# A change to a kernel

A Trainium2 kernel in Tile. Each change is traced through the code before it is run; then its result is given, and at the end why.

## The inputs

From the reference program:

~~~python
kernel_name = 'mk_conv_seq_d2_conv_nchw128_3aed2b'
~~~

The reference program's inputs, by name, type and shape:

~~~text
x: float32 [32, 128, 56, 56]
L0_conv_dw_kernel: float32 [128, 1, 7, 7]
L0_conv_dw_bias: float32 [128]
L0_conv_ln_gamma: float32 [128]
L0_conv_ln_beta: float32 [128]
L0_conv_Wg: float32 [128, 8]
L0_conv_bg: float32 [8]
L0_conv_W1: float32 [8, 128, 512]
L0_conv_b1: float32 [8, 512]
L0_conv_W2: float32 [8, 512, 128]
L0_conv_b2: float32 [8, 128]
L0_conv_layer_scale: float32 [128, 1, 1]
L1_conv_cv1_w: float32 [128, 128]
L1_conv_cv1_b: float32 [128]
L1_conv_dw_w: float32 [128, 1, 3, 3]
L1_conv_bn_g: float32 [128]
L1_conv_bn_b: float32 [128]
L1_conv_bn_m: float32 [128]
L1_conv_bn_v: float32 [128]
L1_conv_ln_g: float32 [128]
L1_conv_ln_b: float32 [128]
L1_conv_in_proj_w: float32 [512, 128]
L1_conv_conv1d_w: float32 [256, 1, 4]
L1_conv_conv1d_b: float32 [256]
L1_conv_x_proj_w: float32 [40, 256]
L1_conv_dt_proj_w: float32 [256, 8]
L1_conv_dt_proj_b: float32 [256]
L1_conv_A_log: float32 [256, 16]
L1_conv_D: float32 [256]
L1_conv_out_proj_w: float32 [128, 256]
L1_conv_cv2_w: float32 [128, 256]
L1_conv_cv2_b: float32 [128]
~~~

## The kernel

This version passes the check below. Parts that the changes do not touch are left out, as marked.

~~~python
import concourse.bass as bass
import concourse.tile as tile
from concourse import mybir
from concourse.masks import make_identity
F32 = mybir.dt.float32
I32 = mybir.dt.int32
AF = mybir.ActivationFunctionType
ALU = mybir.AluOpType
AX = mybir.AxisListType
PSUM = bass.MemoryType.PSUM
DRAM = bass.MemoryType.DRAM
C = 128
RW = C + 2
HW = 56
L = HW * HW
TT = 112
TPI = L // TT
E = 8
FF = 512
KF = FF // 128
GT = 4
DI = 256
DS = 16
DR = 8
DC = 4
XR = DR + 2 * DS
SB = 2
NQ1 = 7
ROWS1 = HW // NQ1
CH1 = L // NQ1
TPC1 = CH1 // TT
POOL_C = (1, 3, 10, 12, 14)
NB0 = 4
def tile_kernel(tc: tile.TileContext, a: dict, out: bass.AP):
    nc = tc.nc
    N = a["x"].shape[0]
    T = N * L
    CAP = int(1.25 * T / E)
    ZR = E * CAP
    COLS = N * TPI
    assert CAP % TT == 0
    x_d = a["x"].rearrange("n c h w -> n c (h w)")
    out_d = out.rearrange("n c h w -> n c (h w)")
    with (
        tc.tile_pool(name="dram", bufs=1, space=DRAM) as dram,
        tc.tile_pool(name="dram2", bufs=3, space=DRAM) as dram2,
        tc.tile_pool(name="const", bufs=1) as const,
    ):
        buf_d = dram.tile([E * CAP, RW], F32, name="buf_d")
        res_d = dram.tile([2 * T, C], F32, name="res_d")
        ident = const.tile([128, 128], F32, name="ident")
        make_identity(nc, ident)
        mean_w = const.tile([128, 128], F32, name="mean_w")
        nc.vector.memset(mean_w, 1.0 / C)
        perm = const.tile([TT, TT], F32, name="perm")
        nc.vector.memset(perm, 0.0)
        for k in (HW - 1, 3 * HW - 1):
            nc.gpsimd.affine_select(
                out=perm, in_=perm, compare_op=ALU.not_equal, fill=1.0, base=-k, pattern=[[1, TT]],
                channel_multiplier=1,
            )
        eps5 = const.tile([128, 1], F32, name="eps5")
        nc.vector.memset(eps5, 1e-5)
        eps6 = const.tile([128, 1], F32, name="eps6")
        nc.vector.memset(eps6, 1e-6)
        def column(v, name):
            t = const.tile([v.shape[0], 1], F32, name=name)
            nc.sync.dma_start(out=t, in_=v.unsqueeze(1))
            return t
        routed = tc.tile_pool(name="route", bufs=1)
        route = routed.__enter__()
        lg = route.tile([TT, E, COLS], F32, name="lg")
        NP = HW // 2
        with (
            tc.tile_pool(name="w1", bufs=1) as wp,
            tc.tile_pool(name="c1", bufs=2) as cp,
            tc.tile_pool(name="pc1", bufs=3, space=PSUM) as pconv,
            tc.tile_pool(name="pi1", bufs=2, space=PSUM) as pin,
            tc.tile_pool(name="po1", bufs=2, space=PSUM) as pot,
            tc.tile_pool(name="pl1", bufs=1, space=PSUM) as plg,
        ):
            wg = wp.tile([C, E], F32, name="wg")
            nc.sync.dma_start(out=wg, in_=a["L0_conv_Wg"])
            def rows(v, n, name):
                t = wp.tile([TT, n], F32, name=name)
                nc.sync.dma_start(out=t, in_=v.partition_broadcast(TT))
                return t
            bg = rows(a["L0_conv_bg"], E, "bg")
            dwb = rows(a["L0_conv_dw_bias"], C, "dwb")
            lng = rows(a["L0_conv_ln_gamma"], C, "lng0")
            lnb = rows(a["L0_conv_ln_beta"], C, "lnb0")
            taps_d = dram.tile([C, 9 * 112], F32, name="taps_d")
            toep_d = dram.tile([TT, C, 4, TT], F32, name="toep_d")
            slots2 = [wp.tile([TT, C, NB0 * (NP + 1)], F32, name=f"xc{i}") for i in range(2)]
            xt = wp.tile([C, (HW + 2) * HW], F32, name="xt")
            nc.gpsimd.memset(xt, 0.0)
            taps = xt[:, : 9 * 112].rearrange("c (y x) -> c y x", x=112)
            nc.sync.dma_start(out=taps[:, 1:8, 52:59], in_=a["L0_conv_dw_kernel"].rearrange("c o h w -> (c o) h w"))
            nc.sync.dma_start(out=taps_d, in_=xt[:, : 9 * 112])
            nc.gpsimd.memset(xt[:, :HW], 0.0)
            def fill(b, i):
                n = b * NB0 + i
                nc.sync.dma_start(out=xt[:, HW : HW + L], in_=x_d[n])
                for j0 in range(0, NP + 1, 4):
                    w = min(4, NP + 1 - j0)
                    p = pin.tile([TT, 4, C], F32, name="p_in")
                    for j in range(w):
                        nc.tensor.transpose(p[:, j, :], xt[:, (j0 + j) * TT : (j0 + j + 1) * TT], ident)
                    o = i * (NP + 1) + j0
                    nc.scalar.copy(slots2[b % 2][:, :, o : o + w], p[:, :w, :].rearrange("p j c -> p c j"))
            def conv(b, c0):
                tp = []
                for c in range(c0, c0 + 4, 2):
                    t = cp.tile([TT, 2, 4, TT], F32, name="toep", bufs=5)
                    if b == 0:
                        for r in range(2):
                            for q in range(2):
                                for o in range(4):
                                    nc.sync.dma_start(
                                        out=t[r * HW : (r + 1) * HW, :, o, q * HW : (q + 1) * HW],
                                        in_=bass.AP(
                                            tensor=taps_d.tensor, offset=c * 1008 + (2 * o + r - q + 1) * 112,
                                            ap=[[1, HW], [1008, 2], [1, HW]],
                                        ),
                                    )
                        nc.gpsimd.dma_start(out=toep_d[:, c : c + 2], in_=t)
                    else:
                        nc.sync.dma_start(out=t, in_=toep_d[:, c : c + 2])
                    tp.append(t)
                s4 = slots2[b % 2][:, c0 : c0 + 4, :].rearrange("p c (i j) -> p c i j", i=NB0)
                pc = pconv.tile([TT, 4, NB0, NP], F32, name="pc")
                for c in range(4):
                    for k, o in enumerate((1, 2, 0, 3)):
                        lo, hi = max(0, 1 - o), min(NP, NP + 2 - o)
                        nc.tensor.matmul(
                            pc[:, c, :, lo:hi], lhsT=tp[c // 2][:, c % 2, o, :],
                            rhs=s4[:, c, :, lo + o - 1 : hi + o - 1], start=k == 0, stop=k == 3,
                        )
                nc.vector.tensor_tensor(
                    s4[:, :, :, :NP].rearrange("p c i j -> p c i j"), pc,
                    dwb[:, c0 : c0 + 4].unsqueeze(2).unsqueeze(3).to_broadcast([TT, 4, NB0, NP]), ALU.add,
                )
            def norm(b, i, q):
# ... lines 144 to 146 left out
                mu = cp.tile([TT, w], F32, name="mu")
                nc.vector.tensor_reduce(mu, xv.rearrange("p c j -> p j c"), AX.X, ALU.add)
                nc.vector.tensor_scalar_mul(mu, mu, -1.0 / C)
                full = [TT, C, w]
                nc.vector.tensor_tensor(xv, xv, mu.unsqueeze(1).to_broadcast(full), ALU.add)
                sq = cp.tile([TT, w, C], F32, name="sq", bufs=1)
                nc.scalar.activation(sq, xv.rearrange("p c j -> p j c"), AF.Square)
                rs = cp.tile([TT, w], F32, name="rs")
                nc.vector.tensor_reduce(rs, sq, AX.X, ALU.add)
                nc.scalar.activation(rs, rs, AF.Sqrt, bias=eps6[:TT], scale=1.0 / C)
                nc.vector.reciprocal(rs, rs)
                xa = cp.tile([TT, w, C], F32, name="xa")
                nc.vector.tensor_tensor(
                    xa, xv.rearrange("p c j -> p j c"), rs.unsqueeze(2).to_broadcast([TT, w, C]), ALU.mult
                )
                nc.gpsimd.tensor_tensor(xa, xa, lng.unsqueeze(1).to_broadcast([TT, w, C]), ALU.mult)
                nc.gpsimd.tensor_tensor(xa, xa, lnb.unsqueeze(1).to_broadcast([TT, w, C]), ALU.add)
                col = (b * NB0 + i) * TPI + q * w
                nc.sync.dma_start(
                    out=res_d[col * TT : (col + w) * TT, :].rearrange("(k p) c -> p k c", p=TT), in_=xa
                )
                pl = plg.tile([TT, w, E], F32, name="p_lg")
                for j0 in range(0, w, 4):
                    g = min(4, w - j0)
                    p = pot.tile([C, 4, TT], F32, name="p_xa")
                    for j in range(g):
                        nc.tensor.transpose(p[:, j, :], xa[:, j0 + j, :], ident[:TT, :TT])
                    xc = cp.tile([C, 4, TT], F32, name="xc_lg")
                    nc.scalar.copy(xc[:, :g, :], p[:, :g, :])
                    for j in range(g):
                        nc.tensor.matmul(pl[:, j0 + j, :], lhsT=xc[:, j, :], rhs=wg, start=True, stop=True)
                nc.vector.tensor_tensor(
                    lg[:, :, col : col + w].rearrange("p e c -> p c e"), pl,
                    bg.unsqueeze(1).to_broadcast([TT, w, E]), ALU.add,
                )
            NB = N // NB0
            for i in range(NB0):
                fill(0, i)
            for b in range(NB + 1):
                work = []
                for i in range(NB0):
                    if b > 0:
                        work += [(norm, b - 1, i, q) for q in range(4)]
                    if b + 1 < NB:
                        work.append((fill, b + 1, i))
                for k in range(C // 4):
                    if b < NB:
                        conv(b, 4 * k)
                    for w in work[k * len(work) // 32 : (k + 1) * len(work) // 32]:
                        w[0](*w[1:])
        with tc.tile_pool(name="zp", bufs=1) as zp:
            zero = zp.tile([TT, 1, RW], F32, name="zero")
            nc.gpsimd.memset(zero, 0.0)
            buf_t = buf_d.rearrange("(k p) c -> p k c", p=TT)
            for k in range(0, E * CAP // TT, 80):
                nc.sync.dma_start(out=buf_t[:, k : k + 80, :], in_=zero.to_broadcast([TT, 80, RW]))
            res_t = res_d.rearrange("(k p) c -> p k c", p=TT)
            for k in range(COLS, 2 * COLS, 64):
                nc.sync.dma_start(out=res_t[:, k : k + 64, :], in_=zero[:, :, :C].to_broadcast([TT, 64, C]))
        with (
            tc.tile_pool(name="rt", bufs=1) as rt,
            tc.tile_pool(name="rs", bufs=2) as rs,
            tc.tile_pool(name="rp", bufs=2, space=PSUM) as rp,
        ):
            ones_tt = rt.tile([TT, TT], F32, name="ones_tt")
            nc.vector.memset(ones_tt, 1.0)
            before = rt.tile([TT, TT], F32, name="before")
            nc.gpsimd.affine_select(
                out=before, in_=ones_tt, compare_op=ALU.is_gt, fill=0.0, base=0,
                pattern=[[1, TT]], channel_multiplier=-1,
            )
            pb = rp.tile([TT, TT], F32, name="p_before", tag="tot")
            nc.tensor.matmul(pb, lhsT=before, rhs=perm, start=True, stop=True)
            half = rt.tile([TT, TT], F32, name="half")
            nc.vector.tensor_copy(half, pb)
            pb = rp.tile([TT, TT], F32, name="p_before", tag="tot")
            nc.tensor.matmul(pb, lhsT=half, rhs=perm, start=True, stop=True)
            nc.vector.tensor_copy(before, pb)
            ones_row = rt.tile([TT, COLS], F32, name="ones_row")
            nc.vector.memset(ones_row, 1.0)
            first = rt.tile([TT, E], F32, name="first")
            for e in range(E):
                nc.vector.memset(first[:, e : e + 1], float(E - e))
            slots = [route.tile([TT, COLS], I32, name=f"slot{k}") for k in range(2)]
            gates = [route.tile([TT, COLS], F32, name=f"gate{k}") for k in range(2)]
            big = [TT, E, COLS]
            first_b = first.unsqueeze(2).to_broadcast(big)
            oh = [rt.tile(big, F32, name=f"oh{k}") for k in range(2)]
            key = rt.tile(big, F32, name="key")
            v = [rt.tile([TT, COLS], F32, name=f"v{k}") for k in range(2)]
            m = rt.tile([TT, COLS], F32, name="m")
            for k in range(2):
                nc.vector.tensor_reduce(v[k], lg.rearrange("p e c -> p c e"), AX.X, ALU.max)
                nc.vector.tensor_tensor(
                    oh[k], lg, v[k].unsqueeze(1).to_broadcast(big), ALU.is_equal
                )
                nc.vector.tensor_tensor(oh[k], oh[k], first_b, ALU.mult)
                nc.vector.tensor_reduce(m, oh[k].rearrange("p e c -> p c e"), AX.X, ALU.max)
                nc.vector.tensor_tensor(
                    oh[k], first_b, m.unsqueeze(1).to_broadcast(big), ALU.is_equal
                )
                if k == 0:
                    nc.vector.scalar_tensor_tensor(lg, oh[0], -3.0e38, lg, ALU.mult, ALU.add)
            w0 = rt.tile([TT, COLS], F32, name="w0")
            w1 = rt.tile([TT, COLS], F32, name="w1")
# ... lines 252 to 257 left out
            nc.vector.tensor_tensor(key, oh[0], oh[1], ALU.add)
            nc.vector.tensor_tensor(key, key, m.unsqueeze(1).to_broadcast(big), ALU.mult)
            cnt = rt.tile([TT, E], F32, name="cnt")
            def totals():
                p = rp.tile([TT, E], F32, name="p_tot", tag="tot")
                nc.tensor.matmul(p, lhsT=ones_tt, rhs=cnt, start=True, stop=True)
                return p
            thr = rt.tile([TT, E], F32, name="thr")
            cand = rt.tile([TT, E], F32, name="cand")
            step = rt.tile([TT, E], F32, name="step")
            nc.vector.memset(thr, 0.5)
            for b in range(1, 25):
                nc.vector.tensor_scalar_add(cand, thr, 2.0**-b)
                for e in range(E):
                    junk = rs.tile([TT, COLS], F32, name="junk")
                    nc.vector.tensor_scalar(
                        junk, key[:, e, :], cand[:, e : e + 1], None, ALU.is_ge, ALU.add,
                        accum_out=cnt[:, e : e + 1],
                    )
                nc.vector.tensor_scalar(step, totals(), float(CAP), 2.0**-b, ALU.is_ge, ALU.mult)
                nc.vector.tensor_tensor(thr, thr, step, ALU.add)
            for e in range(E):
                junk = rs.tile([TT, COLS], F32, name="junk")
                nc.vector.tensor_scalar(
                    junk, key[:, e, :], thr[:, e : e + 1], None, ALU.is_gt, ALU.add,
                    accum_out=cnt[:, e : e + 1],
                )
            room = rt.tile([TT, E], F32, name="room")
            nc.vector.tensor_scalar(room, totals(), -1.0, float(CAP), ALU.mult, ALU.add)
            PB = min(448, COLS)
            NB = COLS // PB
            assert NB * PB == COLS and NB <= 2
            def ranks(mask):
                pin = rp.tile([TT, NB, 512], F32, name="p_in", tag="p_in", bufs=1)
                pall = rp.tile([TT, NB, 512], F32, name="p_all", tag="p_all", bufs=1)
# ... lines 293 to 296 left out
                tot = rs.tile([TT, COLS], F32, name="tot_c")
                nc.scalar.copy(tot.rearrange("p (j t) -> p j t", j=NB), pall[:, :, :PB])
                rk = rs.tile([TT, COLS], F32, name="rk")
                nc.vector.tensor_tensor_scan(rk, ones_row, tot, 0.0, ALU.mult, ALU.add)
# ... lines 301 to 304 left out
            sl = [rt.tile([TT, COLS], F32, name=f"sl{k}") for k in range(2)]
            for k in range(2):
                nc.vector.memset(sl[k], float(ZR))
            for e in range(E):
                gt = rs.tile([TT, COLS], F32, name="gt")
                eq = rs.tile([TT, COLS], F32, name="eq")
                nc.vector.tensor_scalar(gt, key[:, e, :], thr[:, e : e + 1], None, ALU.is_gt)
                nc.vector.tensor_scalar(eq, key[:, e, :], thr[:, e : e + 1], None, ALU.is_equal)
                rk = ranks(eq)
                nc.vector.scalar_tensor_tensor(eq, rk, room[:, e : e + 1], eq, ALU.is_lt, ALU.mult)
                nc.vector.tensor_tensor(gt, gt, eq, ALU.add)
                rk = ranks(gt)
                nc.vector.scalar_tensor_tensor(rk, rk, float(e * CAP - ZR), gt, ALU.add, ALU.mult)
                for k in range(2):
                    nc.vector.tensor_tensor(eq, oh[k][:, e, :], rk, ALU.mult)
                    nc.vector.tensor_tensor(sl[k], sl[k], eq, ALU.add)
            for k, w in enumerate((w0, w1)):
                nc.vector.scalar_tensor_tensor(gates[k], sl[k], float(ZR), w, ALU.is_lt, ALU.mult)
                nc.vector.tensor_copy(slots[k], sl[k])
        def apart(i, group):
            inst = i.ins
            tc.declare_no_dep(inst, group=group, reason="the rows differ")
            tc.add_to_no_dep_group(group, inst)
        with tc.tile_pool(name="dispc", bufs=1) as dc, tc.tile_pool(name="disp", bufs=3) as dp:
            backs = []
            for k in range(2):
                bi = dc.tile([TT, COLS], I32, name=f"bi{k}")
                nc.gpsimd.iota(bi, pattern=[[TT, COLS]], base=k * T, channel_multiplier=1)
                bf = dc.tile([TT, COLS], F32, name=f"bf{k}")
                nc.vector.tensor_copy(bf, bi)
                nc.vector.tensor_scalar(bf, bf, -1.0, float(2 * T), ALU.mult, ALU.add)
                backs.append(bf)
            for n in range(N):
                cols = slice(n * TPI, (n + 1) * TPI)
                for k in range(2):
                    xg = dp.tile([TT, TPI, RW], F32, name=f"xg{k}")
                    nc.sync.dma_start(
                        out=xg[:, :, :C], in_=res_d[n * L : (n + 1) * L, :].rearrange("(k p) c -> p k c", p=TT)
                    )
                    nc.vector.tensor_copy(xg[:, :, C], gates[k][:, cols])
                    nc.vector.tensor_copy(xg[:, :, C + 1], backs[k][:, cols])
                    for j in range(TPI):
                        apart(nc.gpsimd.indirect_dma_start(
                            out=buf_d[:, :],
                            out_offset=bass.IndirectOffsetOnAxis(
                                ap=slots[k][:, n * TPI + j : n * TPI + j + 1], axis=0
                            ),
                            in_=xg[:, j, :], in_offset=None, bounds_check=ZR - 1, oob_is_err=False,
                        ), "scatter")
        routed.__exit__(None, None, None)
        with (
            tc.tile_pool(name="ew", bufs=2) as ew,
            tc.tile_pool(name="eb", bufs=3) as eb,
            tc.tile_pool(name="ept", bufs=2, space=PSUM) as ept,
            tc.tile_pool(name="eph", bufs=3, space=PSUM) as eph,
            tc.tile_pool(name="epy", bufs=2, space=PSUM) as epy,
        ):
            ntile = CAP // TT
            lsr = ew.tile([128, C], F32, name="lsr", bufs=1)
            nc.sync.dma_start(
                out=lsr, in_=a["L0_conv_layer_scale"].rearrange("c a b -> (c a b)").partition_broadcast(128)
            )
            todo = []
            def products(g, xb, xc, w1t, w2t, b1t, b2t):
                hh = eb.tile([128, KF, GT * TT], F32, name="hh")
                for k in range(KF):
                    ph = eph.tile([128, GT * TT], F32, name="ph")
# ... lines 372 to 376 left out
                py = epy.tile([TT, GT, C], F32, name="py")
                for j in range(g):
                    for k in range(KF):
                        nc.tensor.matmul(
                            py[:, j, :], lhsT=hh[:, k, j * TT : (j + 1) * TT], rhs=w2t[:, k, :],
                            start=k == 0, stop=k == KF - 1,
                        )
                to = eb.tile([TT, GT], I32, name="to", bufs=8)
                nc.vector.tensor_scalar(to[:, :g], xb[:, :g, C + 1], -1.0, float(2 * T), ALU.mult, ALU.add)
                ys = eb.tile([TT, GT, C], F32, name="ys", bufs=8)
                nc.vector.tensor_tensor(
                    ys[:, :g, :], py[:, :g, :], b2t.unsqueeze(1).to_broadcast([TT, g, C]), ALU.add
                )
                nc.vector.tensor_tensor(
                    ys[:, :g, :], ys[:, :g, :], xb[:, :g, C : C + 1].to_broadcast([TT, g, C]), ALU.mult
                )
                for j in range(g):
                    apart(nc.gpsimd.indirect_dma_start(
                        out=res_d[:, :],
                        out_offset=bass.IndirectOffsetOnAxis(ap=to[:, j : j + 1], axis=0),
                        in_=ys[:, j, :], in_offset=None, bounds_check=2 * T - 1, oob_is_err=False, compute_op=ALU.add,
                    ), "back")
            for e in range(E):
                w1t = ew.tile([C, FF], F32, name="w1t")
                nc.sync.dma_start(out=w1t, in_=a["L0_conv_W1"][e])
                w2t = ew.tile([128, KF, C], F32, name="w2t")
                nc.sync.dma_start(out=w2t, in_=a["L0_conv_W2"][e].rearrange("(k p) d -> p k d", p=128))
                b1t = ew.tile([128, KF], F32, name="b1t")
                nc.sync.dma_start(out=b1t, in_=a["L0_conv_b1"][e].rearrange("(k p) -> p k", p=128))
                nc.vector.tensor_tensor(w2t, w2t, lsr.unsqueeze(1).to_broadcast([128, KF, C]), ALU.mult)
                b2t = ew.tile([TT, C], F32, name="b2t")
                nc.sync.dma_start(out=b2t, in_=a["L0_conv_b2"][e].partition_broadcast(TT))
                nc.vector.tensor_tensor(b2t, b2t, lsr[:TT, :], ALU.mult)
                for i0 in range(0, ntile, GT):
                    g = min(GT, ntile - i0)
                    r0 = e * CAP + i0 * TT
                    xb = eb.tile([TT, GT, RW], F32, name="xb", bufs=8)
                    nc.sync.dma_start(
                        out=xb[:, :g, :], in_=buf_d[r0 : r0 + g * TT, :].rearrange("(k p) c -> p k c", p=TT)
                    )
                    pt = ept.tile([C, GT * TT], F32, name="ept")
                    for j in range(g):
                        nc.tensor.transpose(pt[:, j * TT : (j + 1) * TT], xb[:, j, :C], ident[:TT, :TT])
                    xc = eb.tile([C, GT * TT], F32, name="xc")
                    nc.scalar.copy(xc[:, : g * TT], pt[:, : g * TT])
                    if todo:
                        products(*todo.pop())
                    todo.append((g, xb, xc, w1t, w2t, b1t, b2t))
            products(*todo.pop())
        with (
            tc.tile_pool(name="w3", bufs=1) as wp,
            tc.tile_pool(name="p3", bufs=2, space=PSUM) as pmm,
        ):
            def mm_tile(name):
                return pmm.tile([128, 512], F32, name=name, tag="mm")
            def load(v, shape, name, pool=wp):
                t = pool.tile(shape, F32, name=name)
                nc.sync.dma_start(out=t, in_=v)
                return t
            def halves(v, name, pool=wp):
                return load(v.rearrange("(h p) -> p h", p=128), [128, 2], name, pool)
# ... lines 438 to 457 left out
            wk = wp.tile([C, DC, DI], F32, name="wk")
            wz = wp.tile([C, DI], F32, name="wz")
            wo = wp.tile([128, 2, C], F32, name="wo")
            dd = wp.tile([128, 2, 128], F32, name="dd")
            dwd = wp.tile([C, 9, C], F32, name="dwd1")
            cv1c = wp.tile([C, C], F32, name="cv1c")
            cv1cb = wp.tile([C, 1], F32, name="cv1cb")
            zb = wp.tile([128, 2], F32, name="zb")
            early = wp.tile([DC - 1, DI], F32, name="early")
            with tc.tile_pool(name="w3t", bufs=1) as wt:
# ... lines 468 to 473 left out
                row = wt.tile([C, 1], F32, name="row")
                nc.vector.tensor_reduce(row, cv1t, AX.X, ALU.add)
                nc.vector.tensor_scalar_mul(row, row, -1.0 / C)
                nc.vector.tensor_scalar(cv1c, cv1t, row, None, ALU.add)
                p = mm_tile("p_mb")
                nc.tensor.matmul(p[:, 0:1], lhsT=mean_w, rhs=cv1b, start=True, stop=True)
                nc.vector.tensor_tensor(cv1cb, cv1b, p[:, 0:1], ALU.subtract)
                gb = wt.tile([128, 2, C], F32, name="gb")
                nc.sync.dma_start(out=gb[:, 0, :], in_=a["L1_conv_ln_g"].partition_broadcast(128))
                nc.sync.dma_start(out=gb[:, 1, :], in_=a["L1_conv_ln_b"].partition_broadcast(128))
                inp = load(a["L1_conv_in_proj_w"].rearrange("(h p) c -> p h c", p=128), [128, 4, C], "inp", wt)
                junk = wt.tile([128, 4, C], F32, name="junk")
                wb = wt.tile([128, 4], F32, name="wb")
                nc.vector.tensor_tensor(junk, inp, gb[:, 1:2, :].to_broadcast([128, 4, C]), ALU.mult)
                nc.vector.tensor_reduce(wb, junk, AX.X, ALU.add)
                nc.vector.tensor_tensor(inp, inp, gb[:, 0:1, :].to_broadcast([128, 4, C]), ALU.mult)
                wm = wt.tile([128, 4], F32, name="wm")
                nc.vector.tensor_reduce(wm, inp, AX.X, ALU.add)
                nc.vector.tensor_scalar_mul(wm, wm, 1.0 / C)
                nc.vector.tensor_tensor(inp, inp, wm.unsqueeze(2).to_broadcast([128, 4, C]), ALU.subtract)
                nc.vector.tensor_copy(zb, wb[:, 2:4])
                c1w = load(
                    a["L1_conv_conv1d_w"].rearrange("(h p) o k -> p h (o k)", p=128), [128, 2, DC], "c1w", wt
                )
                miss = wt.tile([128, 2, DC], F32, name="miss")
                nc.vector.tensor_tensor(miss, c1w, wb[:, 0:2].unsqueeze(2).to_broadcast([128, 2, DC]), ALU.mult)
                for k in range(1, DC):
                    nc.vector.tensor_tensor(miss[:, :, k], miss[:, :, k], miss[:, :, k - 1], ALU.add)
                nc.vector.tensor_tensor(c1b, c1b, miss[:, :, DC - 1], ALU.add)
                p = mm_tile("p_ms")
                for h in range(2):
# ... lines 505 to 508 left out
                    nc.tensor.transpose(p[: DC - 1, h * 128 : (h + 1) * 128], junk[:, h, : DC - 1], ident)
                nc.scalar.copy(early, p[: DC - 1, :DI])
                for k in range(DC + 1):
                    p = mm_tile("p_wk")
                    for h in range(2):
                        if k < DC:
                            s = wt.tile([128, C], F32, name="inx_s", bufs=2)
                            nc.vector.tensor_scalar_mul(s, inp[:, h, :], c1w[:, h, k : k + 1])
                        else:
                            s = inp[:, 2 + h, :]
                        nc.tensor.transpose(p[:, h * 128 : (h + 1) * 128], s, ident)
                    nc.scalar.copy(wk[:, k, :] if k < DC else wz, p[:, :DI])
                cvgt = load(a["cv2_wT"][C:, :], [C, C], "cvgt", wt)
                wop = load(a["L1_conv_out_proj_w"], [C, DI], "wop", wt)
                p = mm_tile("p_wo")
                for h in range(2):
# ... lines 525 to 527 left out
                    )
                nc.scalar.copy(wo.rearrange("p h c -> p (h c)"), p[:, :DI])
            layer1(locals())
def layer1(s):
    nc, tc, N = s["nc"], s["tc"], s["N"]
    ident, eps5, mean_w = s["ident"], s["eps5"], s["mean_w"]
    mm_tile, res_d, x_d, out_d = s["mm_tile"], s["res_d"], s["x_d"], s["out_d"]
    perm, T = s["perm"], s["T"]
    G = N * NQ1
# ... lines 537 to 539 left out
    with (
        tc.tile_pool(name="l1", bufs=1) as one,
        tc.tile_pool(name="l2", bufs=2) as two,
        tc.tile_pool(name="l3", bufs=3) as three,
        tc.tile_pool(name="pda", bufs=2, space=PSUM) as pda,
        tc.tile_pool(name="py3", bufs=1, space=PSUM) as pyp,
    ):
        dts = [one.tile([128, 2, W1], F32, name=f"dt{i}") for i in range(2)]
        for t in dts:
            nc.vector.memset(t[:, :, 0:1], 1e30)
        dbs = [one.tile([128, 2 * W1], F32, name=f"db{i}") for i in range(DS)]
        dbv = [t.rearrange("p (h t) -> p h t", h=2) for t in dbs]
        for t in dbv:
            nc.gpsimd.memset(t[:, :, 0:1], 0.0)
        zeros = one.tile([128, 2], F32, name="zeros")
        nc.vector.memset(zeros, 0.0)
        half3 = one.tile([TT, TPC1], F32, name="half3")
        nc.vector.memset(half3, 1.5)
        xhs = [one.tile([C, ROWS1 + 2, HW + 2], F32, name=f"xh{i}") for i in range(3)]
        for t in xhs:
            nc.vector.memset(t, 0.0)
        def fetch(g):
            n, q = divmod(g, NQ1)
            d = st[g]
            t0 = n * L + q * CH1
            d["x1"] = three.tile([C, CH1], F32, name="x1", bufs=5)
            nc.sync.dma_start(out=d["x1"], in_=x_d[n, :, q * CH1 : (q + 1) * CH1])
            d["yg"] = two.tile([TT, TPC1, 2, C], F32, name="yg")
            for k in range(2):
                r = k * T + t0
                nc.sync.dma_start(
                    out=d["yg"][:, :, k, :], in_=res_d[r : r + CH1, :].rearrange("(j p) c -> p j c", p=TT)
                )
        def moe_pe(g):
            d = st[g]
            yg = d.pop("yg")
            d["p_moe"] = p = mm_tile("p_moe")
            for j in range(TPC1):
                for k in range(2):
                    nc.tensor.matmul(
                        p[:, j * TT : (j + 1) * TT], lhsT=yg[:, j, k, :], rhs=perm,
                        start=k == 0, stop=k == 1,
                    )
        def moe_dve(g):
            d = st[g]
            nc.vector.tensor_tensor(d["x1"], d.pop("p_moe")[:, :CH1], d["x1"], ALU.add)
        def cv1_pe(g):
            d = st[g]
            for name, w in (("p_cv1", s["cv1t"]), ("p_cvc", s["cv1c"])):
                d[name] = p = mm_tile(name)
                nc.tensor.matmul(p[:, :CH1], lhsT=w, rhs=d["x1"], start=True, stop=True)
        def cv1_act(g):
# ... lines 592 to 594 left out
            nc.scalar.activation(
                xh[:, 1 : ROWS1 + 1, 1 : HW + 1], d.pop("p_cv1")[:, :CH1].rearrange("p (r w) -> p r w", w=HW),
                AF.Identity, bias=s["cv1b"],
            )
            sq = d["sq"] = one.tile([C, CH1], F32, name="sq")
            nc.scalar.activation(sq, d.pop("p_cvc")[:, :CH1], AF.Square, bias=s["cv1cb"])
            if q > 0:
                last = st[g - 1]["xh"]
                nc.scalar.copy(last[:, ROWS1 + 1, 1 : HW + 1], xh[:, 1, 1 : HW + 1])
                nc.scalar.copy(xh[:, 0, 1 : HW + 1], last[:, ROWS1, 1 : HW + 1])
            else:
                nc.gpsimd.memset(xh[:, 0, 1 : HW + 1], 0.0)
            if q == NQ1 - 1:
                nc.gpsimd.memset(xh[:, ROWS1 + 1, 1 : HW + 1], 0.0)
        def var_pe(g):
            d = st[g]
            sq = d.pop("sq")
            d["p_var"] = p = mm_tile("p_var")
            for j in range(TPC1):
                nc.tensor.matmul(
                    p[:TT, j : j + 1], lhsT=sq[:, j * TT : (j + 1) * TT], rhs=mean_w[:, 0:1], start=True, stop=True
                )
        def rstd_act(g):
            d = st[g]
            d["v"] = two.tile([TT, TPC1], F32, name="v")
            nc.scalar.activation(d["v"], d.pop("p_var")[:TT, :TPC1], AF.Identity, bias=eps5[:TT])
            d["r"] = two.tile([TT, TPC1], F32, name="r")
            nc.scalar.activation(d["r"], d["v"], AF.Ln)
            nc.scalar.activation(d["r"], d["r"], AF.Exp, scale=-0.5)
        def rstd_pool(g):
            d = st[g]
            v, r = d.pop("v"), d["r"]
            w = two.tile([TT, TPC1], F32, name="rw")
            nc.gpsimd.tensor_tensor(w, r, r, ALU.mult)
            nc.gpsimd.tensor_tensor(w, w, v, ALU.mult)
            nc.gpsimd.tensor_scalar(w, w, -0.5, 1.5, ALU.mult, ALU.add)
            nc.gpsimd.tensor_tensor(r, r, w, ALU.mult)
        def bc_pe(g):
            d = st[g]
            r = d.pop("r")
            d["p_bc"] = p = mm_tile("p_bc")
            for j in range(TPC1):
                nc.tensor.matmul(
                    p[:, j * TT : (j + 1) * TT], lhsT=r[:, j : j + 1].to_broadcast([TT, 128]),
                    rhs=ident[:TT, :TT], start=True, stop=True,
                )
        def te_dve(g):
            d = st[g]
            te = d["te"] = two.tile([C, DC - 1 + CH1], F32, name="te")
            nc.vector.tensor_tensor(
                te[:, DC - 1 :].rearrange("p (r w) -> p r w", w=HW), d["xh"][:, 1 : ROWS1 + 1, 1 : HW + 1],
                d.pop("p_bc")[:, :CH1].rearrange("p (r w) -> p r w", w=HW), ALU.mult,
            )
            if g % NQ1 == 0:
                nc.gpsimd.memset(te[:, : DC - 1], 0.0)
            else:
                nc.gpsimd.tensor_copy(te[:, : DC - 1], st[g - 1]["te"][:, CH1:])
        def xm_pe(g, h):
            d = st[g]
# ... lines 654 to 661 left out
            if first:
                nc.tensor.matmul(
                    p[:, : DC - 1], lhsT=s["early"][:, hs], rhs=ident[: DC - 1, : DC - 1], start=False, stop=True
                )
        def silus(g):
            if g < G:
                d = st[g]
                xm = d["xm"] = two.tile([128, 2, CH1], F32, name="xm")
                zs = d["zs"] = three.tile([128, 2, CH1], F32, name="zs")
# ... lines 671 to 675 left out
                for h in range(2):
# ... lines 677 to 680 left out
                    )
                    ps.append(p)
            if g > 0:
                lt = st[g - 1]["lt"]
# ... lines 685 to 689 left out
        def px_pe(g):
            d = st[g]
            d["p_x"] = p = mm_tile("p_x")
            for h in range(2):
                nc.tensor.matmul(
                    p[:XR, :CH1], lhsT=s["xpt"][:, h, :], rhs=d["xm"][:, h, :], start=h == 0, stop=h == 1
                )
        def px_act(g):
            d = st[g]
            xd = d["xd"] = two.tile([XR, CH1], F32, name="xd")
            nc.scalar.copy(xd, d.pop("p_x")[:XR, :CH1])
            bc_d = d["bc_d"] = s["dram2"].tile([XR, CH1], F32, name="bc_d")
            nc.sync.dma_start(out=bc_d[DR:, :], in_=xd[DR:, :])
        def dt_pe(g):
            d = st[g]
            xd = d.pop("xd")
            d["p_dt"] = []
            for h in range(2):
                p = mm_tile("p_dt")
                nc.tensor.matmul(
                    p[:, :CH1], lhsT=s["dtt"][:, h * 128 : (h + 1) * 128], rhs=xd[:DR, :], start=True, stop=True
                )
                d["p_dt"].append(p)
        def sp_abs(g):
            d = st[g]
            d["dt"] = dts[g % 2]
            d["e"] = one.tile([128, 2, CH1], F32, name="sp_e")
            ps = d.pop("p_dt")
            for h in range(2):
                b = s["dtb"][:, h : h + 1]
                nc.scalar.activation(d["e"][:, h, :], ps[h][:, :CH1], AF.Abs, bias=b)
                nc.scalar.activation(d["dt"][:, h, 1:], ps[h][:, :CH1], AF.Relu, bias=b)
        def sp_exp(g):
            d = st[g]
            nc.scalar.activation(d["e"], d["e"], AF.Exp, scale=-1.0)
            d["u"] = one.tile([128, 2, CH1], F32, name="sp_u")
            nc.scalar.add(d["u"], d["e"], 1.0)
        def sp_r(g):
            d = st[g]
            nc.vector.scalar_tensor_tensor(d["e"], d["u"], 1.0, d["e"], ALU.subtract, ALU.subtract)
        def sp_ln(g):
            d = st[g]
            nc.scalar.activation(d["u"], d["u"], AF.Ln)
        def sp_sub(g):
            d = st[g]
            nc.gpsimd.tensor_tensor(d["u"], d["u"], d.pop("e"), ALU.subtract)
        def sp_add(g):
            d = st[g]
            nc.vector.tensor_tensor(d["dt"][:, :, 1:], d["dt"][:, :, 1:], d.pop("u"), ALU.add)
        def du_pool(g):
            d = st[g]
            d["du"] = two.tile([128, 2, CH1], F32, name="du")
            nc.gpsimd.tensor_tensor(d["du"], d["dt"][:, :, 1:], d["xm"], ALU.mult)
        def lt_pe(g, ts):
            d = st[g]
            if ts[0] == 0:
                d["p_l"] = mm_tile("p_l")
            for t in ts:
                dy, dx = divmod(t, 3)
                nc.tensor.matmul(
                    d["p_l"][:, :CH1], lhsT=s["dwd"][:, t, :], rhs=d["xh"][:, dy : dy + ROWS1, dx : dx + HW],
                    start=t == 0, stop=t == 8,
                )
        def lt_act(g):
            d = st[g]
            d["lt"] = two.tile([C, CH1], F32, name="lt")
            nc.scalar.activation(d["lt"], d.pop("p_l")[:, :CH1], AF.Identity, bias=s["bbi"], scale=s["bsc"])
        def yz_dve(g):
            d = st[g]
            d["yz"] = one.tile([128, 2, CH1], F32, name="yz")
            nc.vector.tensor_tensor(d["yz"], d.pop("py")[:, :, :CH1], d.pop("zs"), ALU.mult)
        def dd_pe(g):
            d = st[g]
            d["py"] = pyp.tile([128, 2, 512], F32, name="py3")
            for h in range(2):
                nc.tensor.matmul(
                    d["py"][:, h, :CH1], lhsT=s["dd"][:, h, :], rhs=d["xm"][:, h, :], start=True, stop=False
                )
        def out_pe(g):
            d = st[g]
            d["p_out"] = p = mm_tile("p_out")
            nc.tensor.matmul(p[:, :CH1], lhsT=s["cvlt"], rhs=d.pop("lt"), start=True, stop=False)
            yz = d.pop("yz")
            for h in range(2):
                nc.tensor.matmul(p[:, :CH1], lhsT=s["wo"][:, h, :], rhs=yz[:, h, :], start=False, stop=h == 1)
        def out_dve(g):
            n, q = divmod(g, NQ1)
            x1 = st[g].pop("x1")
            nc.vector.scalar_tensor_tensor(x1, st[g].pop("p_out")[:, :CH1], s["cv2b"], x1, ALU.add, ALU.add)
            nc.sync.dma_start(out=out_d[n, :, q * CH1 : (q + 1) * CH1], in_=x1)
        def bc_load(u, which):
            g, i = divmod(u, DS)
            if i % SB == 0:
                t = three.tile([128, SB, CH1], F32, name=which)
                r = DR + i + (DS if which == "cb" else 0)
                nc.sync.dma_start(out=t, in_=st[g]["bc_d"][r : r + SB, :].partition_broadcast(128))
                for k in range(SB):
                    units[u + k][which] = t[:, k, :].unsqueeze(1).to_broadcast([128, 2, CH1])
        def db_pool(u):
            g, i = divmod(u, DS)
            nc.gpsimd.tensor_tensor(dbv[i][:, :, 1:], st[g]["du"], units[u].pop("bb"), ALU.mult)
        def exp_act(u):
            g, i = divmod(u, DS)
            da = units[u]["da"] = pda.tile([128, 1024], F32, name="da")
            for h in range(2):
                nc.scalar.activation(
                    da[:, h * W1 : (h + 1) * W1], st[g]["dt"][:, h, :], AF.Exp, scale=s["aneg"][:, h, i : i + 1]
                )
        def scan_dve(u):
            i = u % DS
            w = units[u]
            da = w.pop("da")[:, : 2 * W1]
            hs = three.tile([128, 2 * W1], F32, name="hs", bufs=2) if i in POOL_C else da
            nc.vector.tensor_tensor_scan(hs, da, dbs[i], 0.0, ALU.mult, ALU.add)
            w["hs"] = hs.rearrange("p (h t) -> p h t", h=2)
        def cmul(u, eng):
            w = units[u]
            w["prod"] = three.tile([128, 2, CH1], F32, name="prod", bufs=5)
            eng.tensor_tensor(w["prod"], w["hs"][:, :, 1:], w.pop("cb"), ALU.mult)
        def carry_act(u):
            g, i = divmod(u, DS)
            hs = units[u].pop("hs")
            last = zeros if g % NQ1 == NQ1 - 1 else hs[:, :, CH1]
            nc.scalar.copy(dbv[i][:, :, 0], last)
        def sum_pe(u):
            g, i = divmod(u, DS)
            prod = units[u].pop("prod")
            for h in range(2):
                nc.tensor.matmul(
                    st[g]["py"][:, h, :CH1], lhsT=ident, rhs=prod[:, h, :], start=False, stop=i == DS - 1
                )
        U = DS * G
        work = {}
        def at(off, fn, *args):
            for g in range(G):
                work.setdefault(DS * g + off, []).append((fn, g) + args)
# ... lines 826 to 855 left out
        def valid(u):
            return 0 <= u < U
# ... lines 858 to 889 left out
_TRANSPOSED = {
# ... lines 891 to 896 left out
_REPLACED = ("L1_conv_cv1_w", "L1_conv_x_proj_w", "L1_conv_dt_proj_w", "L1_conv_cv2_w")
def kernel(**inputs):
# ... lines 899 to 907 left out
    for name, v in host.items():
        v = np.ascontiguousarray(v)
        arrays[f"in_{name}"] = v
        args[name] = nc.dram_tensor(f"in_{name}", v.shape, mybir.dt.from_np(v.dtype), kind="ExternalInput").ap()
    shape = host["x"].shape
    out = nc.dram_tensor("out_0", shape, F32, kind="ExternalOutput").ap()
# ... lines 914 to 918 left out
~~~

## The check

Each version is built for the chip and then run in the instruction-level simulator with its race detector on. The run must end, and the outputs must be finite and agree with the reference within bounds. A version can fail by a data race, a semaphore race, a deadlock, NaN or inf, wrong values, a read of memory that it has not written, or a refusal by the build. The simulator fills memory that was never written with NaN and refuses most reads of bytes that still belong to an earlier tile. Tile gives a tile its slot at its first write; tiles of one tag take their slots in the order in which the code first writes them, while other ready work may be reordered; a deadlock over slots is found when the kernel is built.

## Change 1, to the kernel above

~~~diff
--- before.py
+++ after.py
@@ -31,6 +31,8 @@
 TPC1 = CH1 // TT
 POOL_C = (1, 3, 10, 12, 14)
 NB0 = 4
+TS = 62
+TR = 10
 def tile_kernel(tc: tile.TileContext, a: dict, out: bass.AP):
     nc = tc.nc
     N = a["x"].shape[0]
@@ -47,7 +49,10 @@
         tc.tile_pool(name="const", bufs=1) as const,
     ):
         buf_d = dram.tile([E * CAP, RW], F32, name="buf_d")
-        res_d = dram.tile([2 * T, C], F32, name="res_d")
+        res_all = dram.tile([1 + 2 * T, C], F32, name="res_d")
+        res_d = res_all[1:, :]
+        zero = const.tile([TT, 1, RW], F32, name="zero")
+        nc.gpsimd.memset(zero, 0.0)
         ident = const.tile([128, 128], F32, name="ident")
         make_identity(nc, ident)
         mean_w = const.tile([128, 128], F32, name="mean_w")
@@ -89,14 +94,15 @@
             dwb = rows(a["L0_conv_dw_bias"], C, "dwb")
             lng = rows(a["L0_conv_ln_gamma"], C, "lng0")
             lnb = rows(a["L0_conv_ln_beta"], C, "lnb0")
-            taps_d = dram.tile([C, 9 * 112], F32, name="taps_d")
-            toep_d = dram.tile([TT, C, 4, TT], F32, name="toep_d")
+            taps_d = dram.tile([C, TR * TS], F32, name="taps_d")
             slots2 = [wp.tile([TT, C, NB0 * (NP + 1)], F32, name=f"xc{i}") for i in range(2)]
             xt = wp.tile([C, (HW + 2) * HW], F32, name="xt")
             nc.gpsimd.memset(xt, 0.0)
-            taps = xt[:, : 9 * 112].rearrange("c (y x) -> c y x", x=112)
-            nc.sync.dma_start(out=taps[:, 1:8, 52:59], in_=a["L0_conv_dw_kernel"].rearrange("c o h w -> (c o) h w"))
-            nc.sync.dma_start(out=taps_d, in_=xt[:, : 9 * 112])
+            taps = xt[:, : TR * TS].rearrange("c (y x) -> c y x", x=TS)
+            dwk = a["L0_conv_dw_kernel"].rearrange("c o h w -> (c o) h w")
+            for y in range(7):
+                nc.sync.dma_start(out=taps[:, 7 - y, 52:59], in_=dwk[:, y, :])
+            nc.sync.dma_start(out=taps_d, in_=xt[:, : TR * TS])
             nc.gpsimd.memset(xt[:, :HW], 0.0)
             def fill(b, i):
                 n = b * NB0 + i
@@ -111,21 +117,15 @@
             def conv(b, c0):
                 tp = []
                 for c in range(c0, c0 + 4, 2):
-                    t = cp.tile([TT, 2, 4, TT], F32, name="toep", bufs=5)
-                    if b == 0:
-                        for r in range(2):
-                            for q in range(2):
-                                for o in range(4):
-                                    nc.sync.dma_start(
-                                        out=t[r * HW : (r + 1) * HW, :, o, q * HW : (q + 1) * HW],
-                                        in_=bass.AP(
-                                            tensor=taps_d.tensor, offset=c * 1008 + (2 * o + r - q + 1) * 112,
-                                            ap=[[1, HW], [1008, 2], [1, HW]],
-                                        ),
-                                    )
-                        nc.gpsimd.dma_start(out=toep_d[:, c : c + 2], in_=t)
-                    else:
-                        nc.sync.dma_start(out=t, in_=toep_d[:, c : c + 2])
+                    t = cp.tile([TT, 2, 8, TS], F32, name="toep", bufs=5)
+                    for r in range(2):
+                        nc.sync.dma_start(
+                            out=t[r * HW : (r + 1) * HW].rearrange("k c y x -> k c (y x)"),
+                            in_=bass.AP(
+                                tensor=taps_d.tensor, offset=c * TR * TS + (1 - r) * TS,
+                                ap=[[1, HW], [TR * TS, 2], [1, 8 * TS]],
+                            ),
+                        )
                     tp.append(t)
                 s4 = slots2[b % 2][:, c0 : c0 + 4, :].rearrange("p c (i j) -> p c i j", i=NB0)
                 pc = pconv.tile([TT, 4, NB0, NP], F32, name="pc")
@@ -133,7 +133,7 @@
                     for k, o in enumerate((1, 2, 0, 3)):
                         lo, hi = max(0, 1 - o), min(NP, NP + 2 - o)
                         nc.tensor.matmul(
-                            pc[:, c, :, lo:hi], lhsT=tp[c // 2][:, c % 2, o, :],
+                            pc[:, c, :, lo:hi], lhsT=tp[c // 2][:, c % 2, 6 - 2 * o : 8 - 2 * o, :HW],
                             rhs=s4[:, c, :, lo + o - 1 : hi + o - 1], start=k == 0, stop=k == 3,
                         )
                 nc.vector.tensor_tensor(
@@ -194,15 +194,13 @@
                         conv(b, 4 * k)
                     for w in work[k * len(work) // 32 : (k + 1) * len(work) // 32]:
                         w[0](*w[1:])
-        with tc.tile_pool(name="zp", bufs=1) as zp:
-            zero = zp.tile([TT, 1, RW], F32, name="zero")
-            nc.gpsimd.memset(zero, 0.0)
-            buf_t = buf_d.rearrange("(k p) c -> p k c", p=TT)
-            for k in range(0, E * CAP // TT, 80):
-                nc.sync.dma_start(out=buf_t[:, k : k + 80, :], in_=zero.to_broadcast([TT, 80, RW]))
-            res_t = res_d.rearrange("(k p) c -> p k c", p=TT)
-            for k in range(COLS, 2 * COLS, 64):
-                nc.sync.dma_start(out=res_t[:, k : k + 64, :], in_=zero[:, :, :C].to_broadcast([TT, 64, C]))
+        buf_t = buf_d.rearrange("(k p) c -> p k c", p=TT)
+        for k in range(0, E * CAP // TT, 80):
+            nc.sync.dma_start(out=buf_t[:, k : k + 80, :], in_=zero.to_broadcast([TT, 80, RW]))
+        res_t = res_d.rearrange("(k p) c -> p k c", p=TT)
+        for k in range(COLS, 2 * COLS, 64):
+            nc.sync.dma_start(out=res_t[:, k : k + 64, :], in_=zero[:, :, :C].to_broadcast([TT, 64, C]))
+        nc.sync.dma_start(out=res_all[0:1, :], in_=zero[0:1, 0, :C])
         with (
             tc.tile_pool(name="rt", bufs=1) as rt,
             tc.tile_pool(name="rs", bufs=2) as rs,
@@ -329,11 +327,8 @@
             backs = []
             for k in range(2):
                 bi = dc.tile([TT, COLS], I32, name=f"bi{k}")
-                nc.gpsimd.iota(bi, pattern=[[TT, COLS]], base=k * T, channel_multiplier=1)
-                bf = dc.tile([TT, COLS], F32, name=f"bf{k}")
-                nc.vector.tensor_copy(bf, bi)
-                nc.vector.tensor_scalar(bf, bf, -1.0, float(2 * T), ALU.mult, ALU.add)
-                backs.append(bf)
+                nc.gpsimd.iota(bi, pattern=[[TT, COLS]], base=1 + k * T, channel_multiplier=1)
+                backs.append(bi)
             for n in range(N):
                 cols = slice(n * TPI, (n + 1) * TPI)
                 for k in range(2):
@@ -342,7 +337,7 @@
                         out=xg[:, :, :C], in_=res_d[n * L : (n + 1) * L, :].rearrange("(k p) c -> p k c", p=TT)
                     )
                     nc.vector.tensor_copy(xg[:, :, C], gates[k][:, cols])
-                    nc.vector.tensor_copy(xg[:, :, C + 1], backs[k][:, cols])
+                    nc.vector.tensor_copy(xg[:, :, C + 1].bitcast(I32), backs[k][:, cols])
                     for j in range(TPI):
                         apart(nc.gpsimd.indirect_dma_start(
                             out=buf_d[:, :],
@@ -381,9 +376,7 @@
                             py[:, j, :], lhsT=hh[:, k, j * TT : (j + 1) * TT], rhs=w2t[:, k, :],
                             start=k == 0, stop=k == KF - 1,
                         )
-                to = eb.tile([TT, GT], I32, name="to", bufs=8)
-                nc.vector.tensor_scalar(to[:, :g], xb[:, :g, C + 1], -1.0, float(2 * T), ALU.mult, ALU.add)
-                ys = eb.tile([TT, GT, C], F32, name="ys", bufs=8)
+                ys = eb.tile([TT, GT, C], F32, name="ys", bufs=6)
                 nc.vector.tensor_tensor(
                     ys[:, :g, :], py[:, :g, :], b2t.unsqueeze(1).to_broadcast([TT, g, C]), ALU.add
                 )
@@ -392,9 +385,9 @@
                 )
                 for j in range(g):
                     apart(nc.gpsimd.indirect_dma_start(
-                        out=res_d[:, :],
-                        out_offset=bass.IndirectOffsetOnAxis(ap=to[:, j : j + 1], axis=0),
-                        in_=ys[:, j, :], in_offset=None, bounds_check=2 * T - 1, oob_is_err=False, compute_op=ALU.add,
+                        out=res_all[:, :],
+                        out_offset=bass.IndirectOffsetOnAxis(ap=xb[:, j, C + 1 : C + 2].bitcast(I32), axis=0),
+                        in_=ys[:, j, :], in_offset=None, compute_op=ALU.add,
                     ), "back")
             for e in range(E):
                 w1t = ew.tile([C, FF], F32, name="w1t")
@@ -410,7 +403,7 @@
                 for i0 in range(0, ntile, GT):
                     g = min(GT, ntile - i0)
                     r0 = e * CAP + i0 * TT
-                    xb = eb.tile([TT, GT, RW], F32, name="xb", bufs=8)
+                    xb = eb.tile([TT, GT, RW], F32, name="xb", bufs=10)
                     nc.sync.dma_start(
                         out=xb[:, :g, :], in_=buf_d[r0 : r0 + g * TT, :].rearrange("(k p) c -> p k c", p=TT)
                     )
~~~

### Trace

1. The hunks in order.
   - Constants `TS = 62`, `TR = 10`.
   - `res_all` [1+2T, C] in DRAM, with `res_d = res_all[1:, :]`; `zero` moves to the `const` pool.
   - `taps_d` becomes [C, 620]; `toep_d` is removed; seven DMAs load the taps with row 7-y.
   - `conv`: tag `toep` becomes [112, 2, 8, 62], bufs 5, with two loads per tile in every batch.
   - The matmul's `lhsT` is `[:, c % 2, 6 - 2 * o : 8 - 2 * o, :HW]`.
   - Zero fills lose pool `zp`; row 0 of `res_all` is filled.
   - `backs` holds int32 `bi` with base 1 + k*T; `bf` goes.
   - Column C+1 of `xg` is written through `bitcast(I32)`.
   - `to` is removed and `ys` has bufs 6; the scatter targets `res_all`, is indexed by `xb`, and has no bounds check.
   - `xb` has bufs 10.

2. Does the new tap image cover the same rows? The old tile held taps row 2o+r-q+1, that is kernel row 2o+r-q, at column k+m. The new image puts kernel row y in row 7-y. The load offset adds `(1 - r) * TS`, so tile row Y shows image row Y+1-r. The matmul takes Y = 6-2o+q, giving image row 7-(2o+r-q), which is kernel row 2o+r-q.
   - o=0, r=0, q=1: kernel row -1, image row 8, zero.
   - o=1, r=1, q=0: kernel row 3, image row 4.
   - o=3, r=1, q=0: kernel row 7, image row 0, zero.

   All agree with the old kernel.

3. Does a row of 62 instead of 112 let one kernel row run into the next? Partition k, column x reads flat offset k+x from its row, 0 to 110. Taps sit at 52..58. An offset of 62 or more falls in the next row at column k+x-62, at most 48, below 52. So the wrapped element is always zero. Columns 59..61 are zero as well. The wrap is closed by the number 48.

4. Is the source in bounds and written? The largest offset within a channel is 62 + 55 + 495 = 612, below 620. For c = 126 the second channel ends at 127*620 + 612, inside 128*620. `nc.gpsimd.memset(xt, 0.0)` and the seven tap DMAs write `xt[:, :620]`, then `taps_d` takes all of it. The later `memset(xt[:, :HW])` and the `fill` DMA overwrite those bytes only after the tracked read. `fill` writes columns 56..3191, and the lower border 3192..3247 stays zero. The tap image reaches only column 619, so it leaves no tap there.

5. Is the tile fully written before the matmul? r=0 writes partitions 0..55 and r=1 writes 56..111, each 2 channels × 496 elements, and 8*62 = 496. Yes. The stationary operand is [112, 2, 56], partition from dim 0, later dims stepping 62 and 1 inside the row; 112 columns in order q*56+m, the old order. o=3 takes rows 0:2, o=0 rows 6:8. This is one start address with step/count pairs, the form of operand that the Trainium skill's SBUF page describes, so two free dims can be encoded.

6. Slot cycling of `toep`: two tiles per `conv`, five slots. Each is released after its eight matmuls, and the next use of the slot waits on them. With `toep_d` gone, its write by GpSimd and its read in later batches go together, and no remaining line reads it. No cycle arises.

7. Space: `toep` grows from 3584 to 3968 bytes, times five = 1920 bytes. `zero` adds 520 bytes for the whole kernel. If COLS is 896, phase 1's printed tiles, with the slot and gate tiles that `route` also reserves, come to about 212.8 KB, which is about the whole 208 KiB, taking w as 7. The routing phase's printed tiles are about 197 KB. `layer1` cannot be totalled because lines are left out, and its growth is only 520 bytes. In the expert phase, `ys` loses 2*2048 while `xb` gains 2*2080 and `to` goes, a small change.

8. `zero` is written by the GpSimd memset before any DMA reads it, and it lives in a pool open to the end. May the fills now start before the convolution is over? They touch `buf_d`, columns COLS and up of `res_t` (rows T..2T-1 of `res_d`), and row 0 of `res_all`; `norm` writes rows 0..T-1 of `res_d`. Those are disjoint, so an early fill is harmless.

9. Row indices: `iota` gives 1 + k*T + p + 112*col. First: 1. Last: 1 + T + T - 1 = 2T. `res_all` has 2T+1 rows, so all are in range. Row i of `res_all` is row i-1 of `res_d`, so token t of choice k lands at `res_d` row k*T+t, where `fetch` reads `r = k * T + t0`. The old path, 2T-(2T-v), gave the same row.

10. Do integer bits survive in an fp32 column? `tensor_copy` is int32 to int32; the vector page of the Trainium skill says integers are exact below 2^24, and 2T at 32 images is 200,704. The scatter into `buf_d` and the load into `xb` are fp32 to fp32 DMAs that copy bytes. The expert phase computes only on columns :C and C:C+1 of `xb`, so no arithmetic touches the subnormal pattern. The indices are finite as floats.

11. What index does an empty slot carry? `buf_d` starts as zeros, so the index is 0 and the gate is 0. Formerly it gave 2T, dropped by the bounds check. Now it adds `ys` = (finite)*0 = 0 into row 0, which the last fill zeroed. Nothing reads row 0. The Trainium skill's DMA page warns that repeated destinations in one accumulating DMA lose additions; here every addend is zero, so the value is unaffected. Without bounds check no index exceeds 2T.

12. Does that repeat upset ordering? Scatters of group "back" are declared independent because "the rows differ", and for empty slots row 0 no longer differs. If an expert has fewer than CAP candidates, several DMAs can update row 0 unordered. Capacity totals 1.25T against 2T assignments, a mean of 0.25T per expert against a cap of about 0.156T, so balanced routing leaves no empty slot. Whether the inputs are that balanced is not printed. This remains the one possible data race, harmless in value.

13. Lifetime of the index: the scatter now reads `xb` directly, so the slot is held until the DMA has read it. Ten slots with `todo` holding one group leave room, and completion depends on no later `xb`. Real rows stay unique per (k, token). Fills and the dispatch reads of `res_d` lie in the same DRAM tile as `res_all`, so the first scatter waits on them, and `fetch` waits on the scatters.

14. Weighing: tap geometry, bounds, row shift and integer transport all close with numbers. The riskiest new access is the scatter into `res_all[:, :]` with unfilled slots at row 0; for values, the zero gate and the row-0 fill `res_all[0:1, :]` close it. Its overlap across declared-independent DMAs needs underfull experts and is possible, not certain. The forecast is a pass, with a data race as the chief alternative.

Verdict before the run: it passes the check (chance of passing: 77 in 100).

### Result

The version was refused by the build.

~~~text
AssertionError: matmul: the stationary operand (lhsT) lowers to [[992, 112], [62, 2], [1, 56]], which must be a [K, M] pattern with exactly one free dimension (got 3 dims including the partition dim); slice or rearrange lhsT so its free dims merge (the compiler back end: "RHS AP can only have one free dimension")
  line 908, in kernel: tile_kernel(tc, args, out)
  line 194, in tile_kernel: conv(b, 4 * k)
  line 135, in conv: nc.tensor.matmul(
~~~

## Trying a fix

The message concerns line 135, the `nc.tensor.matmul` in `conv`. `toep` is `[TT, 2, 8, TS]`, so a partition row holds 2*8*62 = 992 elements: the `[992, 112]`. The slice `6 - 2 * o : 8 - 2 * o, :HW` takes two rows, 62 apart, and 56 elements of each: `[62, 2], [1, 56]`. They do not merge, because columns 56..61 lie between them. Step 5 of the trace accepted two free dims; with no DoubleRow `perf_mode` set, a stationary operand may have only one once its dims are merged. The `:HW` slice of the 62-wide tile set it off. A repair has to place the two 56-wide rows next to each other, in the order q*56+m. Padding M to 118 instead would move output rows away from the partitions that `s4` uses. Packing during the load keeps the compact `taps_d`. The other printed `lhsT` operands have one free dim.

~~~diff
--- before.py
+++ after.py
@@ -118,13 +118,14 @@
                 tp = []
                 for c in range(c0, c0 + 4, 2):
-                    t = cp.tile([TT, 2, 8, TS], F32, name="toep", bufs=5)
+                    t = cp.tile([TT, 2, 8 * HW], F32, name="toep", bufs=5)
                     for r in range(2):
-                        nc.sync.dma_start(
-                            out=t[r * HW : (r + 1) * HW].rearrange("k c y x -> k c (y x)"),
-                            in_=bass.AP(
-                                tensor=taps_d.tensor, offset=c * TR * TS + (1 - r) * TS,
-                                ap=[[1, HW], [TR * TS, 2], [1, 8 * TS]],
-                            ),
-                        )
+                        for h in range(2):
+                            nc.sync.dma_start(
+                                out=t[r * HW : (r + 1) * HW, h, :].rearrange("k (y x) -> k y x", x=HW),
+                                in_=bass.AP(
+                                    tensor=taps_d.tensor, offset=(c + h) * TR * TS + (1 - r) * TS,
+                                    ap=[[1, HW], [TS, 8], [1, HW]],
+                                ),
+                            )
                     tp.append(t)
                 s4 = slots2[b % 2][:, c0 : c0 + 4, :].rearrange("p c (i j) -> p c i j", i=NB0)
@@ -134,5 +135,5 @@
                         lo, hi = max(0, 1 - o), min(NP, NP + 2 - o)
                         nc.tensor.matmul(
-                            pc[:, c, :, lo:hi], lhsT=tp[c // 2][:, c % 2, 6 - 2 * o : 8 - 2 * o, :HW],
+                            pc[:, c, :, lo:hi], lhsT=tp[c // 2][:, c % 2, (6 - 2 * o) * HW : (8 - 2 * o) * HW],
                             rhs=s4[:, c, :, lo + o - 1 : hi + o - 1], start=k == 0, stop=k == 3,
                         )
~~~

The operand becomes one contiguous run of 112 elements. Its values stay as traced, since columns 56..61 were never used. The largest source offset within a channel is 62 + 434 + 55 + 55 = 606, below 620, and four loads of 8*56 elements fill the tile. `toep` returns to 3584 bytes per slot. The new load has three dims per side, as the old one had. Hidden risks remain: the bitcast index, the scatter without `bounds_check` and repeated row 0 in declared-independent DMAs if an expert is underfull. Chance of passing: 80 in 100.

The patched version passed the check.

The run confirms that `lhsT` as one run of 112 elements is accepted and that values agree; the patched version was not run on a chip. The patch cures the fault and adds no ordering. `toep_d` stays removed, but each tile now takes four loads instead of two, and each load reads runs of 56 elements instead of 496. The scatter without `bounds_check` and its possibly repeated row 0 are unchanged, and no run tested them alone.

## Why change 1 failed

The rule that decides the case comes from the message, and holds where no DoubleRow `perf_mode` is set: a matmul's `lhsT` must be a [K, M] pattern with exactly one free dimension. Two free dims, each of more than one element, count as one only where the outer step equals the inner step times the inner count. A row pitch of `TS` with a slice of `:HW` breaks that equality.

Before the change, `tp[c // 2][:, c % 2, o, :]` on [TT, 2, 4, TT] was one run of 112, because the loads had already put the two blocks q = 0 and q = 1 side by side in the tile. The change moved that arrangement out of the loads and into the operand's slice, where the gap of six columns between the blocks remained. The fault is thus one of form: the trace's element order q*56+m was right, and the same 112 values, stored without the gap, pass the check.

On a chip. The build refuses this version, so no program exists and nothing reaches a chip.

The trace in hindsight. Step 5 went wrong. It wrote the pattern down correctly, "later dims stepping 62 and 1 inside the row", then concluded "so two free dims can be encoded". The SBUF page of the Trainium skill describes operands in general; that a matmul's stationary operand may keep two free dims was assumed from it. Step 14 followed from this: it named the scatter as the riskiest new access, while the build refused the `lhsT` slice.

Steps 2, 3 and 9 hold, and the patched version relies on them. Step 12's possible overlap of row-0 updates remains in it, since the patch does not touch the scatter. That the version passed the check settles nothing about a chip. Step 7's growth of `toep` no longer applies, because the tile is 3584 bytes again.

To carry over. When a change gives a matmul's `lhsT` more than one free dim, as the padded row pitch does here, and no DoubleRow `perf_mode` is set, work out its step and count pairs: the free dims must merge into one, so between dims of more than one element each outer step must equal the inner step times the inner count (here 62 against 56).
